# A change to a kernel

A Trainium2 kernel in raw Bass. Each change is traced through the code before it is run; then its result is given, and at the end why.

## The inputs

From the reference program:

~~~python
kernel_name = 'mk_perceiver_d1_seqx_r8_0be8db'
~~~

The reference program's inputs, by name, type and shape:

~~~text
x: float32 [1, 64, 512]
ctx_4096: float32 [1, 6272, 512]
L0_xattn_Wq: float32 [512, 4096]
L0_xattn_bq: float32 [4096]
L0_xattn_Wkv: float32 [512, 2048]
L0_xattn_bkv: float32 [2048]
L0_xattn_Wo: float32 [4096, 512]
L0_xattn_bo: float32 [512]
L0_attn_codes_attn: int32 [4, 512, 512]
L0_attn_scales_attn: float32 [4, 512, 8]
L0_attn_codes_gu: int32 [2, 1792, 512]
L0_attn_scales_gu: float32 [2, 1792, 8]
L0_attn_codes_down: int32 [512, 1792]
L0_attn_scales_down: float32 [512, 28]
L0_attn_lora_A_h: float32 [6, 16, 512]
L0_attn_lora_A_down: float32 [16, 1792]
L0_attn_lora_B_attn: float32 [4, 512, 16]
L0_attn_lora_B_gu: float32 [2, 1792, 16]
L0_attn_lora_B_down: float32 [512, 16]
L0_ffn_W_base: float32 [512, 512]
L0_ffn_b_base: float32 [512]
L0_ffn_enc0: float32 [32, 512]
L0_ffn_enc1: float32 [8, 512]
L0_ffn_coefs0: float32 [3, 512, 32]
L0_ffn_coefs1: float32 [3, 512, 8]
L0_ffn_mask0: bool [3, 512, 32]
L0_ffn_mask1: bool [3, 512, 8]
~~~

## The kernel

This version passes the check below. Parts that the changes do not touch are left out, as marked.

~~~python
from contextlib import ExitStack
import numpy as np
import concourse.bass as bass
from concourse import mybir
ALU = mybir.AluOpType
ACT = mybir.ActivationFunctionType
AX_X = mybir.AxisListType.X
F32 = mybir.dt.float32
F32R = mybir.dt.float32r
I32 = mybir.dt.int32
U16 = mybir.dt.uint16
U8 = mybir.dt.uint8
BF16 = mybir.dt.bfloat16
P = 128
HID = 512
KT = HID // P
TOK = 64
KEYS = 6272
D = 128
NKV = 8
G = 4
NH = NKV * G
ROWS = G * TOK
RT = ROWS // P
CT = 7
CHUNK = CT * P
NCH = KEYS // CHUNK
HALF = CHUNK // 2
SCALE = float(1.0 / np.sqrt(D))
FFN = 1792
FT = FFN // P
RANK = 16
R0, R1, NEXP = 32, 8, 3
RR = R0 + R1
QBLK = 64
NF4 = [-1.0, -0.6961928009986877, -0.5250730514526367, -0.39491748809814453, -0.28444138169288635,
       -0.18477343022823334, -0.09105003625154495, 0.0, 0.07958029955625534, 0.16093020141124725,
       0.24611230194568634, 0.33791524171829224, 0.44070982933044434, 0.5626170039176941,
       0.7229568362236023, 1.0]
TW = 512
def lines_above():
    return [(NF4[p + 1] - NF4[p], NF4[p] - (NF4[p + 1] - NF4[p]) * p) for p in (8, 10, 12, 14)]
def lines_below():
    slopes = [NF4[p] - NF4[p + 1] for p in (0, 2, 4)] + [(NF4[5] - NF4[7]) / 2.0]
    return [(a, -NF4[p] - a * p) for a, p in zip(slopes, (0, 2, 4, 6))]
LINES = lines_above() + lines_below()
ATT_TILES = 4 * KT
GU_COLS = 2 * FFN // TW
GU_TILES = KT * GU_COLS
NT = ATT_TILES + GU_TILES + FT
EXTRA = NT - NCH * NKV
PIECE = CHUNK // 4
PIECES = KT * (CHUNK // PIECE)
PT_TILES = 4
PLACES = 5
FIRST_WQ_PIECE = 5
# ... lines 57 to 66 stand in the diff
def split_matmuls(nc, out, hi, lo, rhi, rlo, start=True, stop=True):
    nc.tensor.matmul(out, hi, rhi, start=start, stop=False)
    nc.tensor.matmul(out, hi, rlo, start=False, stop=False)
    return nc.tensor.matmul(out, lo, rhi, start=False, stop=stop)
def wait_apart(eng, sem, value, passed):
    eng.wait_ge(sem, value)
    eng.sem_inc(passed, 1)
def perceiver_block(nc, x, ctx_t, wq, bq, wkv, bk, bv, wo, bo, codes, scales, lora_a, lora_a_down, lora_b,
                    lora_b_down, w_base, b_base, enc, coefs, mask, fourier, ident_in, out):
    with ExitStack() as top:
        def sem(name):
            return top.enter_context(nc.semaphore(name))
        where = {}
        def sb(stack, name, shape, dt):
            handle = stack.enter_context(nc.sbuf_tensor(name, shape, dt))
            where[name] = nc.sbuf_base - 4 * int(np.prod(shape[1:]))
            return handle
        def psum(stack, name, shape):
            return stack.enter_context(nc.psum_tensor(name, shape, F32))
        weights = nc.dram_tensor("expanded_weights", [NT - EXTRA, P, TW], F32).ap()
        ident = sb(top, "ident", [P, P], F32)
        acc = sb(top, "acc", [P, NKV, RT, D], F32)
        denom = sb(top, "denom", [P, NKV, RT], F32)
        mins = sb(top, "mins", [P, NKV, RT, 4], F32)
        bv_sb = sb(top, "bv_sb", [P, NKV], F32)
        phase1 = ExitStack()
        wkv_hi = sb(phase1, "wkv_hi", [P, KT, 2 * NKV * D], F32R)
        wkv_lo = sb(phase1, "wkv_lo", [P, KT, 2 * NKV * D], F32R)
        q_hi = sb(phase1, "q_hi", [P, NKV, ROWS], F32R)
        q_lo = sb(phase1, "q_lo", [P, NKV, ROWS], F32R)
        bk_sb = sb(phase1, "bk_sb", [P, NKV], F32)
        even_hi = sb(phase1, "ctx_even_hi", [P, KT, CHUNK], F32R)
        even_lo = sb(phase1, "ctx_even_lo", [P, KT, CHUNK], F32R)
        whole(nc, ctx_t, x, wq, bq, wkv, bk, bv, codes, scales, weights, wo, bo, lora_a, lora_a_down, lora_b, lora_b_down,
              w_base, b_base, enc, coefs, mask, fourier, ident_in, out, ident, acc, denom, mins, bk_sb, bv_sb, wkv_hi,
              wkv_lo, q_hi, q_lo, even_hi, even_lo, where, sem, sb, psum)
        phase1.close()
def whole(nc, ctx_t, x, wq, bq, wkv, bk, bv, codes, scales, weights, wo, bo, lora_a, lora_a_down, lora_b, lora_b_down,
          w_base, b_base, enc, coefs, mask, fourier, ident_in, out, ident, acc, denom, mins, bk_sb, bv_sb, wkv_hi,
          wkv_lo, q_hi, q_lo, even_hi, even_lo, where, sem, sb, psum):
    with ExitStack() as st:
        ctx_st = sb(st, "ctx_st", [P, PIECE], F32)
        ctx_hi = [even_hi, sb(st, "ctx_odd_hi", [P, KT, CHUNK], F32R)]
        ctx_lo = [even_lo, sb(st, "ctx_odd_lo", [P, KT, CHUNK], F32R)]
        v_hi = sb(st, "v_hi", [P, CT, 2 * D], F32R)
# ... lines 112 to 114 left out
        probs = sb(st, "probs", [P, RT, CHUNK], F32)
        pt_hi = sb(st, "pt_hi", [P, PT_TILES, ROWS], F32R)
        pt_lo = sb(st, "pt_lo", [P, PT_TILES, ROWS], F32R)
        probs_r = sb(st, "probs_r", [P, RT, CHUNK], F32R)
        ident_r = sb(st, "ident_r", [P, P], F32R)
        o_t = sb(st, "o_t", [P, ROWS], F32)
        small = sb(st, "drop_and_offsets", [P, RT + 4], F32)
        drop, offsets = small[:, 0:RT], small[:, RT:RT + 4]
        alpha = sb(st, "alpha", [P, 4, RT], F32)
        rowsum = sb(st, "rowsum", [P, 4, RT], F32)
# ... lines 125 to 137 left out
        alpha_ready, exp_ready, denom_scaled = sem("alpha_ready"), sem("exp_ready"), sem("denom_scaled")
        pt_psum, pt_rounded, pt_split = sem("pt_psum"), sem("pt_rounded"), sem("pt_split")
        o_psum, o_out, ot_psum, ot_added = sem("o_psum"), sem("o_out"), sem("ot_psum"), sem("ot_added")
# ... lines 141 to 145 left out
        probs_moved, ident_r_in = sem("probs_moved"), sem("ident_r_in")
        NB = NCH * NKV
# ... lines 148 to 182 left out
        RING_ODD = 6
# ... lines 184 to 187 left out
        GU_FIRST = ATT_TILES
# ... lines 189 to 197 left out
        def over(name, shape, place, skip=0):
            return nc.alloc_sbuf_tensor_at(name, shape, F32, offset=where[place] + skip)
# ... lines 200 to 206 left out
        x_in_sb = over("x_in_sb", [TOK, HID], "probs")
        xhat = over("xhat0", [TOK, HID], "probs", 4 * HID)
        stats0 = over("stats0", [TOK, 6], "probs", 8 * HID)
        mv0 = over("mv0", [TOK, 4], "probs", 8 * HID + 32)
# ... lines 211 to 218 left out
        def place_in_turn(place, tensors):
            got, skip = [], 0
            for name, shape in tensors:
                got.append(over(name, shape, place, skip))
# ... lines 223 to 238 left out
        bb_sb, lb_d, e_d, w_four, z2t = place_in_turn("probs", (
# ... lines 240 to 254 left out
        q_psum, q_out, q_turned, q_biased = sem("q_psum"), sem("q_out"), sem("q_turned"), sem("q_biased")
# ... lines 256 to 275 left out
        def tile_quarters(n):
# ... lines 277 to 279 left out
            pair, which = divmod(m - RING_ODD, 4)
            slab = ring_hi if which % 2 == 0 else ring_lo
            first = (which // 2 * NKV + 2 * pair) * D
            return slab[:, :, first:first + 2 * D]
        def last_use(m):
            if m < RING_ODD:
                return v_use(NCH - 2, NKV - 2, CT - 1)
            pair, which = divmod(m - RING_ODD, 4)
            if which < 2:
                return k_use(NCH - 1, 2 * pair, 1)
            return v_use(NCH - 1, 2 * pair, CT - 1)
# ... lines 291 to 294 left out
        def tile_number(n, j):
            tile = 2 * n - NH - (KT if n > FOUR[-1] else 0)
            pair, k = divmod((tile - GU_FIRST) // 2, KT)
            if tile >= GU_FIRST and pair < GU_PAIRS:
                return GU_FIRST + 2 * KT * pair + KT * j + k
# ... lines 300 to 309 left out
        def wkv_piece(slab, w):
            if w == 0 or w == SECOND_KEY:
                return slab[:, :, (w // NKV) * D:(w // NKV + 1) * D]
            first = (w % 2 * NKV + w // 2 * 2) * D
            return slab[:, :, first:first + 2 * D]
        def wkv_turn(w):
            return 2 if w == SECOND_KEY else w if w < 2 else w + 1
        FIRST_PARTS = ((0, 0, 1), (0, 1, 1), (1, 0, 2), (2, 0, 1), (2, 1, 1), (3, 0, 1), (3, 1, 1))
        FIRST_DONE = ((1, 2), (3, 3), (4, 5), (6, 7))
        def place_of(k):
            return 2 * (k % 2) + k // 2
        TURNS = ("z", "a", "y", "z2")
        def step(name):
            if name not in names:
                names[name] = sem(name)
            return names[name]
        block = st.enter_context(nc.Block())
        @block.sync
        def _(sp):
            def load_ctx(s, piece, first=False):
                if not first:
                    sp.wait_ge(ctx_split, PIECES * (s - 1) + piece)
                k, q = piece // 4, piece % 4
                sp.dma_start(ctx_st[:], ctx_t[s, k, :, q * PIECE:(q + 1) * PIECE]).then_inc(ctx_in, 16)
            def codes_of(n, first=False):
                if not first:
                    sp.wait_ge(code_narrow, n)
                sp.dma_start(code[:], codes[n]).then_inc(code_in, 16)
            def scales_of(n, first=False):
                if not first:
                    sp.wait_ge(scaled, n)
                for b in range(2):
                    sp.dma_start(scale[b * QBLK:(b + 1) * QBLK, :],
                                 scales[n, b].partition_broadcast(QBLK)).then_inc(scale_in, 16)
            def load_slot(n):
                if n >= WB:
                    old = n - WB
                    if old in SUMMED:
                        sp.wait_ge(step("qkv_summed"), max(1, old - SUMMED[0] - KT + 1))
                    else:
                        sp.wait_ge(w_used, old + 1 if old < SUMMED[0] else old + 1 - len(SUMMED))
                if WO_SLOTS <= n < SLOTS and n not in FOUR:
                    sp.wait_ge(weight_out, 16 * (tile_number(n, 1) + 1))
                for j in range(2):
                    sp.dma_start(tile_of(n, j), as_quarters(tile_source(n, j))).then_inc(w_in[n % WB], 16)
# ... lines 355 to 366 stand in the diff
                for n in range(first, end):
                    load_slot(n)
            def load_wq(h):
                if h >= 2:
                    sp.wait_ge(q_psum, h - 1)
                sp.dma_start(wq_sb[h % 2][:], wq[:, :, h * TW:(h + 1) * TW]).then_inc(wq_in[h % 2], 16)
            def load_wkv(w):
                sp.dma_start(wkv_piece(wkv_raw, w), wkv_piece(wkv, w)).then_inc(wkv_in[w], 16)
            sp.dma_start(x_in_sb[:], x).then_inc(x_in, 16)
            sp.dma_start(ctx_raw[:, 0], ctx_t[0, 0]).then_inc(first_in[0], 16)
            sp.dma_start(ident[:], ident_in).then_inc(ident_in_sb, 16)
            sp.dma_start(ctx_raw[:, 2], ctx_t[0, 2]).then_inc(first_in[2], 16)
            load_wq(0)
            load_wkv(1)
            load_wq(1)
            codes_of(0, True)
            scales_of(0, True)
            load_wq(2)
            for w in range(2, 4):
                load_wkv(w)
            codes_of(1)
            def chunk(s, last):
                for pair in range(NKV // 2):
                    n = NKV * s + 2 * pair
                    start = n == 0
                    def load(place):
                        piece = ctx_piece(s, pair, place)
                        if piece is not None:
                            load_ctx(s + 1, piece, start and piece == 0)
                    end = last and pair == NKV // 2 - 1
                    if start:
                        load_wq(3)
                        load(0)
                        codes_of(n + 2)
                        load_wq(4)
                        load(1)
# ... lines 403 to 415 stand in the diff
                        load_wkv(7)
                        tile_out(n + 1)
# ... lines 418 to 424 stand in the diff
                    tile_out(n)
                    scales_of(n + 1)
                    load(3)
                    if last:
                        ring_slots(2 * pair)
                    if last and pair == 0:
# ... lines 431 to 437 stand in the diff
                        ring_slots(2 * pair + 1)
                        for dst, src in rows:
                            sp.dma_start(dst, src).then_inc(rows_in, 16)
                        sp.wait_ge(step("lb_o_cleared"), 1)
                        for dst, src in smalls:
                            sp.dma_start(dst, src).then_inc(small_in, 16)
                        sp.wait_ge(scores_psum, 4 * NB)
                        for dst, src in gateds:
                            sp.dma_start(dst, src).then_inc(gated_in, 16)
                        for slot in range(WB, WB + 6):
                            load_slot(slot)
                        codes_of(n + 3)
                    tile_out(n + 1)
                    scales_of(n + 2)
                    if last and not end:
                        ring_slots(2 * pair + 1)
            chunk(0, False)
            for s in range(1, NCH - 1):
                chunk(s, False)
            chunk(NCH - 1, True)
            sp.wait_ge(pt_psum, 4 * NB)
            for slot in range(WB + 6, SLOTS):
                load_slot(slot)
            sp.wait_ge(step("lb_d_cleared"), 1)
            for dst, src in late:
                sp.dma_start(dst, src).then_inc(late_in, 16)
            for slot in range(SLOTS, ITEMS):
                load_slot(slot)
            sp.wait_ge(step("final"), 1)
            sp.dma_start(out[:, HALF_COLS[0]], res[LOWER, :]).then_inc(step("stored"), 16)
            sp.wait_ge(step("stored"), 32)
        @block.gpsimd
        def _(pool):
            def split_ctx(s, piece, half):
                n, k = PIECES * (s - 1) + piece, piece // 4
                keys = slice(piece % 4 * PIECE, (piece % 4 + 1) * PIECE)
                wait_apart(pool, ctx_rounded, n + 1, pool_passed)
                nc.gpsimd.tensor_tensor(ctx_lo[half][:, k, keys], ctx_st[:], ctx_hi[half][:, k, keys].bitcast(F32),
                                        ALU.subtract).then_inc(ctx_split, 1)
            def narrow(n, first=False):
                wait_apart(pool, code_in, 16 * (n + 1), pool_passed)
                if not first:
                    wait_apart(pool, act_lines, 4 * n, pool_passed)
                    wait_apart(pool, pool_lines, 4 * n, pool_passed)
                nc.gpsimd.tensor_copy(code16[:], code[:]).then_inc(code_narrow, 1)
# ... lines 483 to 497 left out
            def join(n):
# ... lines 499 to 507 left out
                place = slots[:, 3, :] if n < NB else extra[:, n - NB, :]
                nc.gpsimd.tensor_tensor(place, slots[:, 0, :], scale[:], ALU.mult).then_inc(scaled, 1)
# ... lines 510 to 518 left out
            def add_rowsum(i, h):
# ... lines 520 to 523 left out
                wait_apart(pool, exp_ready, 2 * i + 2, pool_passed)
# ... lines 525 to 537 left out
            def chunk(s, par, last):
                for pair in range(NKV // 2):
                    n = NKV * s + 2 * pair
                    def split(place):
                        piece = ctx_piece(s, pair, place)
                        if piece is not None:
                            split_ctx(s + 1, piece, 1 - par)
                    if s == 0 and pair == 2:
                        wait_apart(pool, q_split, NKV, pool_passed)
                        nc.gpsimd.memset(acc[:, NKV // 2:NKV], 0.0).then_inc(cleared, 1)
                    if last and pair == 1:
                        sum_coefs()
                    end = last and pair == NKV // 2 - 1
# ... lines 551 to 553 left out
                    add_rowsum(n, 2 * pair)
# ... lines 555 to 561 left out
                    add_rowsum(n + 1, 2 * pair + 1)
# ... lines 563 to 579 left out
            wait_apart(pool, pt_psum, 4 * NB, pool_passed)
# ... lines 581 to 592 left out
        def _(pe):
            def project_keys(place, half, h, c, k):
                cols = slice(h * D, (h + 1) * D)
                keys = slice(c * HALF, (c + 1) * HALF)
                m = split_matmuls(nc, place, wkv_hi[:, k, cols], wkv_lo[:, k, cols],
# ... lines 598 to 601 left out
            def turn_output(i):
                pe.wait_ge(o_out, i + 1)
                if i == 0:
                    pe.wait_ge(q_biased, NKV)
                else:
                    pe.wait_ge(ot_added, i)
                for r in range(RT):
                    m = nc.tensor.transpose(p_ot[:, r * D:(r + 1) * D], o_t[:, r * P:(r + 1) * P], ident[:])
                m.then_inc(ot_psum, 1)
            def turn_probs(i, c):
                if i < NB - 1:
                    pe.wait_ge(probs_moved, 32 * (i + 1))
                else:
                    pe.wait_ge(exp_ready, 2 * i + 2)
                if 4 * i + c >= 2:
                    pe.wait_ge(pt_split, 4 * i + c - 1)
                for t in range(2 * c, min(2 * c + 2, CT)):
                    for r in range(RT):
                        col = (t % 2) * ROWS + r * P
                        keys = slice(t * P, (t + 1) * P)
                        if i < NB - 1:
                            m = nc.tensor.transpose(p_t[:, c % 2, col:col + P].bitcast(F32R), probs_r[:, r, keys], ident_r[:])
                        else:
                            m = nc.tensor.transpose(p_t[:, c % 2, col:col + P], probs[:, r, keys], ident[:])
                m.then_inc(pt_psum, 1)
            def query_product(h):
                pe.wait_ge(wq_in[h % 2], 16 * (h // 2 + 1))
                if h >= LATE_QUERY:
                    pe.wait_ge(q_biased, h)
                elif h >= 1:
                    pe.wait_ge(q_out, h)
                for k in range(KT):
                    for i in range(2):
                        m = nc.tensor.matmul(query_place(h)[HALVES[i], :], xt[:, k], wq_sb[h % 2][:, k, HALF_COLS[i]],
                                             start=(k == 0), stop=(k == KT - 1))
                m.then_inc(q_psum, 1)
            def query_turn(h):
                pe.wait_ge(q_out, h + 1)
                if h >= 1:
                    pe.wait_ge(q_biased, h)
                for k in range(2):
                    m = nc.tensor.transpose(p_ot[:, ROWS + k * P:ROWS + (k + 1) * P], q_part[:, k * D:(k + 1) * D], ident[:])
                m.then_inc(q_turned, 1)
            def scores(i, h):
                if i < NKV:
                    pe.wait_ge(q_split, h + 1)
                for c in range(2):
                    use = kv_number["k", i - 1, c]
                    pe.wait_ge(kv_split, (LAST_KV if i == NB - 1 and c == 1 else use) + 1)
                    for r in range(RT):
# ... lines 652 to 655 left out
            def value_tile(i, h, half, t):
# ... lines 657 to 659 left out
                pair = h // 2 * 2
                cols = slice((NKV + pair) * D, (NKV + pair + 2) * D)
# ... lines 662 to 716 left out
            def turn_attention(h):
# ... lines 718 to 720 left out
                for r in range(RT):
                    m = nc.tensor.transpose(pb[h % 2][:, r * P:(r + 1) * P], acc[:, h, r, :], ident[:])
                m.then_inc(attn_turned, 1)
            def add_low_rank(bank, lhs, rhs):
                for i in range(2):
                    m = nc.tensor.matmul(bank[HALVES[i], 0:TW // 2], lhs, rhs[:, HALF_COLS[i]], start=False, stop=True)
                return m
            def project_out(h, half=None):
                pe.wait_ge(attn_t, h + 1)
                for g in range(0, G, 2) if half is None else (2 * half,):
                    stream(wo_psum, [ot[:, h, (g + j) * TOK:(g + j + 1) * TOK] for j in range(2)], h + g == 0,
                           h == NKV - 1 and g == G - 2)
            def next_keys(i, h, half, c):
                nh, nhalf = (h + 1, half) if h + 1 < NKV else (0, 1 - half)
                if c == 0:
                    pe.wait_ge(scores_out, 4 * i + 1)
                else:
                    pe.wait_ge(scores_out, 4 * i + 4)
                    pe.wait_ge(kv_split, kv_number["k", i, 1] - 1)
                for k in range(KT):
                    project_keys(k_place(h, c), nhalf, nh, c, k)
            def first_block(h, half):
                scores(0, h)
                query_product(1)
                pe.wait_ge(wkv_split, wkv_turn(1) + 1)
                for t in value_tiles(0):
                    if t == 0:
                        query_turn(1)
                    if t == 2:
                        query_product(2)
                    if t == 4:
                        query_turn(2)
                    if t == 5:
                        query_product(3)
                    value_tile(0, h, half, t)
                query_turn(3)
                query_product(4)
                pe.wait_ge(wkv_split, wkv_turn(SECOND_KEY) + 1)
                next_keys(0, h, half, 0)
                query_turn(4)
                query_product(5)
                next_keys(0, h, half, 1)
            def block_work(s, h, half):
                i = NKV * s + h
                scores(i, h)
                if i == 1:
# ... lines 767 to 773 stand in the diff
                    pe.wait_ge(wkv_split, wkv_turn((h + 1) // 2 * 2) + 1)
                if h + 1 == NKV:
# ... lines 776 to 782 stand in the diff
                if i > 2:
                    turn_output(i - 2)
                if s == 0 and h % 2 == 0:
                    pe.wait_ge(wkv_split, wkv_turn(h + 1) + 1)
# ... lines 787 to 799 stand in the diff
                i = NB - 1
                scores(i, NKV - 1)
                turn_probs(i - 1, 0)
                turn_probs(i - 1, 1)
                turn_output(i - 2)
                pe.wait_ge(scores_out, 4 * NB)
                turn_attention(0)
                turn_attention(1)
                project_out(0)
                weigh_values(i - 1, 0, SPLIT_TILE)
                turn_probs(i - 1, 2)
                turn_probs(i - 1, 3)
                project_out(1)
                weigh_values(i - 1, SPLIT_TILE, CT)
                turn_attention(2)
                turn_probs(i, 0)
                turn_attention(3)
                project_out(2)
                turn_output(i - 1)
                turn_probs(i, 1)
                turn_attention(4)
                project_out(3)
                weigh_values(i, 0, SPLIT_TILE)
                turn_probs(i, 2)
                turn_probs(i, 3)
                project_out(4)
            pe.wait_ge(cleared, 1)
            for _ in range(8):
                nc.tensor.matmul(p_t[:, 0, 0:2 * P], acc[:, 0, 0, :], acc[:, 0, :, :].rearrange("p r d -> p (r d)"),
                                 start=True, stop=True)
            pe.wait_ge(wkv_split, 1)
            for k in range(KT):
                for c in range(2):
                    pe.wait_ge(first_split, FIRST_DONE[k][c])
                    project_keys(k_place(NKV - 1, c), 0, 0, c, k)
                if k == 0:
                    pe.wait_ge(ident_in_sb, 16)
                    pe.wait_ge(xhat_ready, 1)
                    for kx in range(KT):
                        t = nc.tensor.transpose(p_ot[:, kx * TOK:(kx + 1) * TOK], xhat[:, kx * P:(kx + 1) * P],
                                                ident[0:TOK, 0:TOK])
                    t.then_inc(xt_psum, 1)
            pe.wait_ge(xt_ready, 1)
            query_product(0)
            query_turn(0)
# ... lines 845 to 861 left out
            turn_output(NB - 1)
# ... lines 863 to 963 left out
                if n == 3:
                    turn_gated(GU_PAIRS)
            low_down(0, FT - EXTRA)
            pe.wait_ge(step("h_t"), GU_STEPS)
            low_down(FT - EXTRA, FT).then_inc(step("low_d"), 1)
            pe.wait_ge(scaled, NT)
            for e in range(EXTRA):
                for i in range(2):
                    nc.tensor.matmul(down_psum[HALVES[i], 0:TW // 2], ht[:, FT - EXTRA + e],
                                     extra[:, e, HALF_COLS[i]], start=False, stop=False)
            pe.wait_ge(late_in, 16 * len(late))
            pe.wait_ge(step("e_d"), 1)
            add_low_rank(down_psum, e_d[:], lb_d[:]).then_inc(step("d_psum"), 1)
            mean_and_turn(1, xb)
            z2ts = [z2t[:, place_of(k)] for k in range(KT)]
            pe.wait_ge(step("copied"), TURNS.index("z2") + 1)
            for k in range(KT):
                for i in range(2):
                    m = nc.tensor.matmul(pb[RANK_BANK][i * TOK:i * TOK + RR, 0:TOK], en[:, k], z2ts[k], start=(k == 0),
                                         stop=(k == KT - 1))
            m.then_inc(step("low_f"), 1)
            swap_moments(1)
            for n in range(KT // 2):
                stream(wo_psum, z2ts[2 * n:2 * n + 2], n == 0)
            pe.wait_ge(step("e_f"), 1)
            pe.wait_ge(step("folded_out"), 1)
            for i in range(2):
                rank_rows = slice(i * TOK, i * TOK + RR)
                m = nc.tensor.matmul(wo_psum[HALVES[i], 0:TW // 2], e_f[rank_rows, :], w_four[rank_rows, :], start=False,
                                     stop=True)
            m.then_inc(step("f_psum"), 1)
        @block.scalar
        def _(act):
            def round_kv(use, dst, src, bias=None):
                act.wait_ge(kv_psum, use + 1)
                nc.scalar.activation(dst, src, ACT.Identity, bias=0.0 if bias is None else bias).then_inc(kv_rounded, 1)
            def round_keys(i, h, c):
                nh = (h + 1) % NKV
                round_kv(kv_number["k", i, c], k_hi[:, c * HALF:(c + 1) * HALF], k_place(h, c), bk_sb[:, nh:nh + 1])
            def round_values(i, t):
                round_kv(kv_number["v", i // 2, t], v_hi[:, t], p_kv[:, v_bank(i, t), 0:2 * D])
            def round_probs(i, c):
                act.wait_ge(pt_psum, 4 * i + c + 1)
                n, at = min(2, CT - 2 * c), 2 * c % PT_TILES
                nc.scalar.activation(pt_hi[:, at:at + n, :].rearrange("p t q -> p (t q)"),
                                     p_t[:, c % 2, 0:n * ROWS], ACT.Copy).then_inc(pt_rounded, 1)
            def output_out(i):
                act.wait_ge(o_psum, i + 1)
                nc.scalar.activation(o_t[:], p_o[:, 0:ROWS], ACT.Copy).then_inc(o_out, 1)
            def round_ctx(s, h, par, place):
                piece = ctx_piece(s, h // 2, place)
                if piece is None:
                    return
                if s == 0 and piece == FIRST_WQ_PIECE:
                    act.wait_ge(q_split, NKV)
                act.wait_ge(ctx_in, 16 * (PIECES * s + piece + 1))
                keys = slice(piece % 4 * PIECE, (piece % 4 + 1) * PIECE)
                nc.scalar.activation(ctx_hi[1 - par][:, piece // 4, keys], ctx_st[:], ACT.Copy).then_inc(ctx_rounded, 1)
            def lines(n, first=0, last=4):
                act.wait_ge(code_narrow, n + 1)
                for k, (j, slot) in enumerate(ACT_LINES[first:last], first):
                    if n >= 1:
                        if k < 3:
                            act.wait_ge(merged, 6 * (n - 1) + 3 + k)
                        else:
                            act.wait_ge(joined, n)
                    nc.scalar.activation(slots[:, slot, :], code16[:], ACT.Identity, bias=offsets[:, k:k + 1],
                                         scale=LINES[j][0]).then_inc(act_lines, 1)
            def load_table(function, place):
                nc.scalar.activation(spare[:, place:place + 1], ident[:, 0:1], function)
            def root(n):
                act.wait_ge(step("variance"), n + 1)
                nc.scalar.activation(mv[:, n, 3:4], mv[:, n, 2:3], ACT.Sqrt).then_inc(step("deviation"), 1)
            def divide(h):
                act.wait_ge(inverted, h + 1)
                act.wait_ge(ot_added, (NCH - 1) * NKV + h + 1)
                for r in range(RT):
                    m = nc.scalar.activation(acc[:, h, r, :], acc[:, h, r, :], ACT.Copy, scale=denom[:, h, r:r + 1])
                m.then_inc(divided, 1)
            def query_out(h):
                act.wait_ge(q_psum, h + 1)
                if h >= 1:
                    act.wait_ge(q_turned, h)
                nc.scalar.activation(q_part[:], query_place(h), ACT.Copy).then_inc(q_out, 1)
            def round_first(k, c, n):
                act.wait_ge(first_in[k], 16)
                keys = slice(c * HALF, (c + n) * HALF)
                nc.scalar.activation(even_hi[:, k, keys], ctx_raw[:, k, keys], ACT.Copy).then_inc(first_rounded, 1)
            def round_wkv(w):
                act.wait_ge(wkv_in[w], 16)
                nc.scalar.activation(wkv_piece(wkv_hi, w), wkv_piece(wkv_raw, w), ACT.Copy).then_inc(wkv_rounded, 1)
            def weigh(i, h, half, r):
                now = 0 if half else 3
                if r == 0:
                    act.wait_ge(max_ready, i + 1)
# ... lines 1059 to 1064 stand in the diff
                round_values(0, 0)
                weigh(0, 0, 0, 1)
                for t in range(1, CT):
# ... lines 1068 to 1073 stand in the diff
                        round_wkv(SECOND_KEY)
                    if t == 4:
                        round_wkv(2)
                query_out(4)
                round_keys(0, 0, 0)
                query_out(5)
                round_ctx(0, 0, 0, 1)
                round_keys(0, 0, 1)
                lines(1)
            def block_work(s, h, half, last):
                i = NKV * s + h
                if i >= 2:
# ... lines 1086 to 1100 stand in the diff
                    round_ctx(s, h, half, 3)
                for n, t in enumerate(value_tiles(i)[:SPLIT_TILE]):
                    round_values(i, t)
                    if n == 1 and i < NKV - 2:
                        round_wkv(h + 2)
                    elif n == 1:
                        lines(i + 1, 0, 1)
                    if n == 2:
                        lines(i + 1, 0 if i < NKV - 2 else 1, 2)
                    if h % 2 == 0 and n == 2:
                        round_ctx(s, h, half, 1)
                if i == 1:
                    lines(i + 1, 0, 2)
                round_keys(i, h, 1)
                if i == 1:
                    query_out(6)
                for t in value_tiles(i)[SPLIT_TILE:]:
                    round_values(i, t)
                round_ctx(s, h, half, 2 if h % 2 == 0 else 4)
                if last and h >= 2:
                    divide(h - 2)
                lines(i + 1, 2, 4)
            def last_block():
                i = NB - 1
                output_out(i - 2)
                round_probs(i - 1, 0)
                round_probs(i - 1, 1)
                weigh(i, NKV - 1, 0, 0)
                weigh(i, NKV - 1, 0, 1)
                round_probs(i - 1, 2)
                round_probs(i - 1, 3)
                divide(NKV - 3)
                output_out(i - 1)
                for c in range(2):
                    round_probs(i, c)
                divide(NKV - 2)
                for c in range(2, 4):
                    round_probs(i, c)
            act.dma_start(wkv_piece(wkv_raw, 0), wkv_piece(wkv, 0)).then_inc(wkv_in[0], 16)
            for k in (1, 3):
                act.dma_start(ctx_raw[:, k], ctx_t[0, k]).then_inc(first_in[k], 16)
            act.dma_start(wkv_piece(wkv_raw, SECOND_KEY), wkv_piece(wkv, SECOND_KEY)).then_inc(wkv_in[SECOND_KEY], 16)
            round_wkv(0)
            act.wait_ge(var_ready, 1)
            nc.scalar.activation(mv0[:, 3:4], mv0[:, 2:3], ACT.Sqrt).then_inc(std_ready, 1)
# ... lines 1146 to 1153 left out
            query_out(0)
# ... lines 1155 to 1182 left out
        def _(dve):
# ... lines 1184 to 1202 left out
            def add_output(i, h):
                dve.wait_ge(alpha_ready, i + 1)
                dve.wait_ge(ot_psum, i + 1)
                par = h % 4
                for r in range(RT):
# ... lines 1208 to 1210 left out
            def score_stats(i, h, half):
                now = 0 if half else 3
                if i > 0:
                    dve.wait_ge(probs_moved, 32 * i)
                for c in range(2):
                    for r in range(RT):
                        dve.wait_ge(scores_psum, 4 * i + 2 * c + r + 1)
                        nc.vector.tensor_scalar(probs[:, r, c * HALF:(c + 1) * HALF], s_place(h, c, r), -SCALE, None,
# ... lines 1219 to 1231 left out
            def merge(n, k):
# ... lines 1233 to 1236 left out
                elif k == 1:
                    dve.wait_ge(pool_lines, 4 * n + 2)
                    larger(2, 3)
                elif k == 2:
                    dve.wait_ge(merged, 6 * n + 2)
                    larger(0, 2)
                elif k == 3:
                    dve.wait_ge(act_lines, 4 * n + 4)
                    larger_or_zero(4, 5)
                elif k == 4:
# ... lines 1247 to 1301 left out
            def finish_query(h):
                dve.wait_ge(q_turned, h + 1)
                if h >= 1:
                    dve.wait_ge(q_split, h)
                for i in range(2):
                    m = nc.vector.tensor_tensor(q_f[:, i * P:(i + 1) * P].rearrange("p (k t) -> p k t", k=2),
                                                p_ot[:, ROWS:2 * ROWS].rearrange("p (k i t) -> p k i t", k=2, i=2)[:, :, i],
                                                bq_sb[:, G * h + 2 * i:G * h + 2 * i + 2].unsqueeze(2).broadcast_to(
                                                    [P, 2, TOK]), ALU.add)
                m.then_inc(q_biased, 1)
                dve.wait_ge(q_biased, h + 1)
                nc.vector.tensor_copy(q_hi[:, h], q_f[:]).then_inc(q_rounded, 1)
                dve.wait_ge(q_rounded, h + 1)
                nc.vector.tensor_tensor(q_lo[:, h], q_f[:], q_hi[:, h].bitcast(F32), ALU.subtract).then_inc(q_split, 1)
            def split_first(part, k, c, n):
                dve.wait_ge(first_rounded, part + 1)
                keys = slice(c * HALF, (c + n) * HALF)
                nc.vector.tensor_tensor(even_lo[:, k, keys], ctx_raw[:, k, keys], even_hi[:, k, keys].bitcast(F32),
                                        ALU.subtract).then_inc(first_split, 1)
            def split_wkv(w):
                dve.wait_ge(wkv_rounded, wkv_turn(w) + 1)
                nc.vector.tensor_tensor(wkv_piece(wkv_lo, w), wkv_piece(wkv_raw, w), wkv_piece(wkv_hi, w).bitcast(F32),
                                        ALU.subtract).then_inc(wkv_split, 1)
            def first_block():
                score_stats(0, 0, 0)
                for t in range(CT):
                    split_values(0, t)
                    if t < 6:
                        merge(0, t)
                    if t in (1, 3, 6):
                        finish_query({1: 1, 3: 2, 6: 3}[t])
                    if t == 3:
                        split_wkv(SECOND_KEY)
                    if t == 4:
                        split_wkv(2)
                split_keys(0, 0, 0)
                finish_query(4)
                split_keys(0, 0, 1)
            def block_work(s, h, half, last):
                i = NKV * s + h
                score_stats(i, h, half)
                split_probs(i - 1, 0)
                split_probs(i - 1, 1)
                merge(i, 0)
                if i == 1:
                    finish_query(5)
                merge(i, 1)
# ... lines 1349 to 1355 stand in the diff
                    split_wkv(3)
                if i == 6:
                    dve.wait_ge(cleared, 2)
                if i > 2:
                    add_output(i - 2, (h - 2) % NKV)
                if last and h >= 2:
                    invert(h - 2)
                tiles = value_tiles(i)[:SPLIT_TILE]
                for n in range(3):
                    if n < len(tiles):
                        split_values(i, tiles[n])
                    merge(i, 3 + n)
                if 1 < i < NKV - 2:
                    split_wkv(h + 2)
# ... lines 1370 to 1378 stand in the diff
            def last_block():
                i = NB - 1
                score_stats(i, NKV - 1, 0)
                split_probs(i - 1, 0)
                split_probs(i - 1, 1)
                attention_t(0)
                attention_t(1)
                add_output(i - 2, NKV - 3)
                invert(NKV - 3)
                merge(i, 0)
                merge(i, 1)
                split_probs(i - 1, 2)
                split_probs(i - 1, 3)
                merge(i, 2)
                merge(i, 3)
                attention_t(2)
                split_probs(i, 0)
                attention_t(3)
                add_output(i - 1, NKV - 2)
                invert(NKV - 2)
                split_probs(i, 1)
                attention_t(4)
                merge(i, 4)
                split_probs(i, 2)
                split_probs(i, 3)
                merge(i, 5)
            dve.wait_ge(x_in, 16)
            nc.vector.bn_stats(stats0[:], x_in_sb[:]).then_inc(ln_step, 1)
            dve.wait_ge(ln_step, 1)
            nc.vector.bn_aggr(mv0[:, 0:2], stats0[:]).then_inc(ln_step, 1)
            dve.wait_ge(ln_step, 2)
            nc.vector.tensor_scalar(mv0[:, 2:3], mv0[:, 1:2], EPS, None, ALU.add).then_inc(var_ready, 1)
            split_wkv(0)
            dve.wait_ge(std_ready, 1)
            nc.vector.reciprocal(mv0[:, 2:3], mv0[:, 3:4]).then_inc(ln_step, 1)
            dve.wait_ge(ln_step, 3)
            nc.vector.tensor_scalar(xhat[:], x_in_sb[:], mv0[:, 0:1], mv0[:, 2:3], ALU.subtract,
                                    ALU.mult).then_inc(xhat_ready, 1)
            for part, (k, c, n) in enumerate(FIRST_PARTS):
                split_first(part, k, c, n)
                if part == 2:
                    dve.wait_ge(xt_psum, 1)
                    nc.vector.tensor_copy(xt[:], p_ot[:, 0:KT * TOK].rearrange("p (k t) -> p k t", k=KT)).then_inc(
                        xt_ready, 1)
            dve.wait_ge(vecs_in, 48)
            for c in range(2):
                split_keys(-1, NKV - 1, c)
            finish_query(0)
# ... lines 1427 to 1594 left out
~~~

## The check

Each version is built for the chip and then run in the instruction-level simulator with its race detector on. The run must end, and the outputs must be finite and agree with the reference within bounds. A version can fail by a data race, a semaphore race, a deadlock, NaN or inf, wrong values, a read of memory that it has not written, or a refusal by the build. The simulator fills memory that was never written with NaN and refuses most reads of bytes that still belong to an earlier tile.

## Change 1, to the kernel above

~~~diff
--- before.py
+++ after.py
@@ -57,10 +57,10 @@
 def ctx_piece(s, pair, place):
     if s > 0:
         piece = PLACES * pair + place
-    elif pair == 0:
-        piece = (0, 1, PIECES, 2, 3)[place]
+    elif pair < 2:
+        piece = ((0, 1, PIECES, 2, 3), (4, PIECES, 5, 6, 7))[pair][place]
     else:
-        piece = PLACES * pair + place - 1
+        piece = PLACES * pair + place - 2
     return piece if piece < PIECES and s < NCH - 1 else None
 EPS = 1e-5
 HIGHEST = 3.0e38
@@ -355,12 +355,6 @@
             def tile_out(n):
                 sp.wait_ge(scaled, n + 1)
                 sp.dma_start(weights[n], slots[:, 3, :]).then_inc(weight_out, 16)
-            def move_probs(i):
-                if i > 0:
-                    sp.wait_ge(pt_psum, 4 * i)
-                for r in range(RT):
-                    sp.wait_ge(exp_ready, 2 * i + 1 + r)
-                    sp.dma_start(probs_r[:, r].bitcast(F32), probs[:, r]).then_inc(probs_moved, 16)
             def ring_slots(h):
                 first, end = AHEAD[h]
                 sp.wait_ge(kv_psum, max(last_use(m) for m in range(first, end)) + 1)
@@ -403,13 +397,11 @@
                         load_wq(5)
                         load_wkv(4)
                         load_wkv(5)
-                        move_probs(n)
                         tile_out(n)
                         scales_of(n + 1)
                         load_wq(6)
                         load_wq(7)
                         load(3)
-                        move_probs(n + 1)
                         codes_of(n + 3)
                         load(4)
                         load_wkv(6)
@@ -418,7 +410,6 @@
                         scales_of(n + 2)
                         continue
                     load(0)
-                    move_probs(n)
                     codes_of(n + 2)
                     load(1)
                     load(2)
@@ -431,7 +422,6 @@
                         for dst, src in ((co, coefs), (mk, mask)):
                             sp.dma_start(dst[:], src).then_inc(coef_in, 16)
                     if not end:
-                        move_probs(n + 1)
                         codes_of(n + 3)
                     load(4)
                     if end:
@@ -767,7 +757,7 @@
                     query_turn(5)
                     pe.wait_ge(ident_r_in, 16)
                 if i == 2:
-                    query_product(7)
+                    query_turn(6)
                 turn_probs(i - 1, 0)
                 turn_probs(i - 1, 1)
                 if s == 0 and h + 1 < NKV:
@@ -776,7 +766,7 @@
                     pe.wait_ge(ctx_split, PIECES * (s + 1))
                 next_keys(i, h, half, 0)
                 if i == 2:
-                    query_turn(7)
+                    query_product(7)
                 weigh_values(i - 1, 0, SPLIT_TILE)
                 turn_probs(i - 1, 2)
                 turn_probs(i - 1, 3)
@@ -787,13 +777,13 @@
                 for t in value_tiles(i)[:SPLIT_TILE]:
                     value_tile(i, h, half, t)
                 if i == 2:
-                    turn_output(0)
+                    query_turn(7)
                 next_keys(i, h, half, 1)
                 if i == 1:
                     query_product(6)
                 weigh_values(i - 1, SPLIT_TILE, CT)
-                if i == 1:
-                    query_turn(6)
+                if i == 2:
+                    turn_output(0)
                 for t in value_tiles(i)[SPLIT_TILE:]:
                     value_tile(i, h, half, t)
             def last_block():
@@ -1059,6 +1049,12 @@
                     nc.scalar.activation(alpha[:, h % 4, :], drop, ACT.Exp).then_inc(alpha_ready, 1)
                 nc.scalar.activation(probs[:, r, :], probs[:, r, :], ACT.Exp, bias=mins[:, h, r, now:now + 1],
                                      scale=-1.0, accum_out=rowsum[:, h % 4, r:r + 1]).then_inc(exp_ready, 1)
+            def move_probs(i):
+                if i > 0:
+                    act.wait_ge(pt_psum, 4 * i)
+                act.wait_ge(exp_ready, 2 * i + 2)
+                for r in range(RT):
+                    act.dma_start(probs_r[:, r].bitcast(F32), probs[:, r]).then_inc(probs_moved, 16)
             def first_block():
                 query_out(1)
                 weigh(0, 0, 0, 0)
@@ -1068,6 +1064,8 @@
                     if t in (2, 5):
                         query_out(2 if t == 2 else 3)
                     round_values(0, t)
+                    if t == 1:
+                        move_probs(0)
                     if t == 2:
                         round_ctx(0, 0, 0, 0)
                     if t == 3:
@@ -1086,15 +1084,16 @@
                     output_out(i - 2)
                 round_probs(i - 1, 0)
                 round_probs(i - 1, 1)
-                if i == 2:
-                    query_out(7)
                 weigh(i, h, half, 0)
                 weigh(i, h, half, 1)
                 round_keys(i, h, 0)
                 if h % 2 == 0:
                     round_ctx(s, h, half, 0)
+                if i == 2:
+                    query_out(7)
                 round_probs(i - 1, 2)
                 round_probs(i - 1, 3)
+                move_probs(i)
                 if i == 1:
                     round_wkv(3)
                 if h % 2 == 1:
@@ -1349,7 +1348,7 @@
                 split_keys(i, h, 0)
                 merge(i, 2)
                 if i == 2:
-                    finish_query(7)
+                    finish_query(6)
                 split_probs(i - 1, 2)
                 split_probs(i - 1, 3)
                 if i == 1:
@@ -1370,9 +1369,8 @@
                 for t in tiles[3:]:
                     split_values(i, t)
                 split_keys(i, h, 1)
-                if i == 1:
-                    finish_query(6)
                 if i == 2:
+                    finish_query(7)
                     add_output(0, 0)
                 for t in value_tiles(i)[SPLIT_TILE:]:
                     split_values(i, t)
~~~

### Trace

1. The hunks in order:
   - `ctx_piece`: for s=0, pair 1 becomes 4, none, 5, 6, 7, and later pairs `PLACES * pair + place - 2`. It drives `ctx_st`, `ctx_in`, `ctx_rounded` and `ctx_split`.
   - SP: `move_probs` and its four calls go (`probs`, `probs_r`, waits on `pt_psum` and `exp_ready`).
   - PE block 2: `query_turn(6)` comes first, `query_product(7)` follows `next_keys(2,…,0)`, `query_turn(7)` precedes `next_keys(2,…,1)`, and `turn_output(0)` follows the second `weigh_values`. PE block 1 loses `query_turn(6)`. Touched: `p_ot`, `o_t`, `q_part`, `q_*`.
   - ACT: a `move_probs` on its own DMA queue, called in `first_block` at t=1 and after `round_probs(i-1,3)`. `query_out(7)` moves after `round_ctx` place 0.
   - DVE: `finish_query(6)` goes into block 2, and `finish_query(7)` goes to just before `add_output(0, 0)`.

2. Pieces. `PIECES` = 4·(896/224) = 16. New s=0 order: 0,1,–,2,3 | 4,–,5,6,7 | 8..12 | 13,14,15,16→None,None. Each of 0..15 occurs once and in order, so `sp.wait_ge(ctx_split, PIECES * (s - 1) + piece)` and `ctx_in` 16·(piece+1) keep their counts. PE waits `ctx_split` 16 at h=7; reached.

3. Does piece 5 hang? ACT rounds it at the end of block 2 and waits `q_split` 8 there. DVE reaches `finish_query(7)` after `split_keys(2,…,1)`, which needs ACT's `round_keys(2,…,1)`, earlier on ACT. `query_turn(7)` needs `q_out` 8 from `query_out(7)`, also earlier. No cycle.

4. Moving probs. For i=1 ACT waits `pt_psum` 4 (all turns of block 0 have read `probs_r`) and `exp_ready` 4 (both exps complete, so the DMA does not read ahead of the ACT pipeline), then adds 32. PE waits `probs_moved` 64 for block 1; DVE waits 64 before `score_stats(2)` overwrites `probs`. The next pair is issued only after `pt_psum` 8, which follows PE's wait for 64, so the 64 cannot be met by later increments. Block 54 is the last to move; block 55 turns `probs` directly. ACT-issued DMA is HWDGE per the Trainium skill, and source and destination have the same dtype through the bitcast, so no cast arises.

5. Does `move_probs(0)` come too early? It has no `pt_psum` wait, but it follows two exps and waits `exp_ready` 2. Any earlier overlay on `probs_r` stands in left-out lines, so that is not decided here. The SP removal also takes out ordering for overlays; the printed loads keep their own waits (`scores_psum`, `lb_o_cleared`, `kv_psum`).

6. Queries in blocks 1 and 2. `query_product(6)` in block 1; `query_out(6)` waits `q_psum` 7 and `q_turned` 6. Block 2: `query_turn(6)` waits `q_out` 7 and `q_biased` 6. DVE `finish_query(6)` follows `split_keys(2,…,0)`, whose keys PE projects before `query_product(7)`. If 7 ≥ `LATE_QUERY`, PE waits `q_biased` 7, which DVE can give. `query_out(7)` waits `q_turned` 7, so `q_part` is free. `query_turn(7)` waits `q_out` 8 and `q_biased` 7. No cycle and no stale `q_part`.

7. Could `query_product(7)` collide in PSUM with `weigh_values(1, 0, SPLIT_TILE)`, which now follows it with no `q_out` wait? `query_place` is left out. `query_product(6)` already stands in front of a `weigh_values` that way, and the late wait is on `q_biased`, the reader of `p_ot`; this points to `p_ot`, not `p_o`. In `p_ot`, `turn_output(0)` waits `q_biased` 8, so DVE and ACT have both left the bank. Nothing printed makes a fault here.

8. `o_t`. ACT writes it in `output_out(i)`, whose only wait is `act.wait_ge(o_psum, i + 1)`. PE reads it in `turn_output(i)`. What keeps `output_out(i)` off `o_t` until `turn_output(i-1)` has read it? In a middle block, i=10, PE runs `turn_output(8)` and then `weigh_values(9, SPLIT_TILE, CT)`, which completes output 9 and so must raise `o_psum` to 10. `output_out(9)` waits for 10, so it follows the read. MATMULs complete in order per the Trainium skill, so the increment covers the transposes.

9. In block 2 after the change PE runs `weigh_values(1, SPLIT_TILE, CT)` and only then `turn_output(0)`. `o_psum` reaches 2 before the transposes that read output 0. ACT block 3 opens with `output_out(1)`, waiting just `o_psum` 2. The order of step 8 is gone unless ACT waits for something later on PE.

10. Candidates on ACT between the two. The tail of block 2 is `value_tiles(2)[SPLIT_TILE:]`, where a `kv_psum` wait would follow `turn_output(0)`. Is that tail empty? Pairs hold 7 tiles, shared by an even and an odd block. For i≥3 odd, ACT's `lines` at n=1 and n=2 need three tiles in the first slice, so even blocks have at most four. DVE's `for t in tiles[3:]` has use only if `SPLIT_TILE` ≥ 4, which fits `PT_TILES = 4` and `weigh_values(…, 0, SPLIT_TILE)` running before slots are refilled. The tail loop is used by block 54, since `last_block` makes no value tiles and block 54 must make all seven; `LAST_KV` in `scores` agrees. So block 2 has tiles 0..3 and an empty tail. The definitions are left out, so this is inference; a tile in the tail would supply the order.

11. Remaining ACT waits. `round_ctx` place 2 (piece 5): `q_split` 8, which `finish_query(7)` gives before `add_output(0, 0)`; that says nothing about `turn_output(0)`. `lines(3, 2, 4)`: `code_narrow` 4, `merged` 17 and `joined` 3. DVE issues all merges of block 2 before `finish_query(7)`, so they do not follow `ot_psum` either. ACT never waits `ot_psum`; its `ot_added` wait is only in `divide`, in the last chunk. None orders the write.

12. Other consequences. `add_output(0, 0)` waits `ot_psum` 1, and `turn_output(1)` in block 3 waits `ot_added` 1; both are met. From block 3 on, `turn_output(i-2)` again stands before the second `weigh_values`, so the gap is the one pair: `turn_output(0)` reading against `output_out(1)` writing.

13. Weighing. Pieces, DMA counts and query chains close. The open fault is the write-after-read on `o_t`: PE's transposes of output 0 and ACT's copy of output 1 have no wait between them if block 2's tail is empty, which the tile counts indicate. A race detector flags that whatever the timing. The forecast is a data race, with doubt left for the unprinted `value_tiles` and `SPLIT_TILE`.

Verdict before the run: it fails with a data race (chance of passing: 23 in 100).

### Result

The version failed with a data race.

~~~text
RaceCondition: Single-core race (core 0)
WRITE(o_t) without proper synchronization with prior op READ(o_t) which is PE instruction #427, but this WRITE is only synchronized with PE instructions through #426.
Prior Instruction I-3792 :  PE Matmult wait:S[q_biased]>=8 out=[dt.float32@p_ot_set:[[512, 128], [1, 128]]] in=[dt.float32@ident_set:[[128, 128], [1, 128]], dt.float32@o_t_set:[[256, 128], [1, 128]]] start_tensor_calc=True stop_tensor_calc=True is_transpose=True tile_size=(128, 128) tile_position=(0, 0) 
Current Instruction I-11912 : ACT Activation wait:S[o_psum]>=2 out=[dt.float32@o_t_set:[[256, 128], [1, 256]]] in=[dt.float32@p_o_set:[[512, 128], [1, 256]], 0, 1, 0] func=ActivationFunctionType.Copy  update:S[o_out]++1
~~~

## Trying a fix

Steps 8 to 10 found this: PE #427 is the transpose of `o_t` in `turn_output(0)`, while ACT I-11912, `output_out(1)`, waits only `o_psum` 2, which covers PE through #426. `turn_output(0)` must again precede the second `weigh_values`, yet follow `next_keys(2,…,1)`, on which its `q_biased` 8 depends.

~~~diff
--- before.py
+++ after.py
@@ -782,7 +782,7 @@
                 if i == 1:
                     query_product(6)
-                weigh_values(i - 1, SPLIT_TILE, CT)
                 if i == 2:
                     turn_output(0)
+                weigh_values(i - 1, SPLIT_TILE, CT)
                 for t in value_tiles(i)[SPLIT_TILE:]:
                     value_tile(i, h, half, t)
~~~

`o_psum` 2 now follows the transposes of output 0, so `output_out(1)` cannot overtake them. The new risk is a deadlock: PE holds the second `weigh_values` until `q_biased` 8. `finish_query(7)` needs `query_turn(7)` and the keys from `next_keys(2,…,1)`, both earlier on PE, and no printed wait before it needs output 1. A later fault of the moved DMAs over left-out overlays could still show; passing is likely. Chance of passing: 86 in 100.

The patched version passed the check.

The run confirms that the moved call cures the fault, with no deadlock or second fault in the check; the patched version was not run on a chip. The cause's "must again precede" is too strong: a wait in `output_out` for a count raised after the read would also order the write. That `q_biased` 8 depends on `next_keys(2,…,1)` rests partly on the left-out `split_keys`. The second `weigh_values` loses its freedom to run before `q_biased` 8.

## Why change 1 failed

The deciding rule comes from the code and the message: a write on another engine must be ordered, by its own wait or through an earlier one, after the read of the old contents. Before the change `turn_output(0)` stood ahead of the second `weigh_values`, so the wait on `o_psum` covered the read too.

The Trainium skill's overview says that engines run in parallel, synchronized only through semaphores. A chip could therefore turn output 1 in place of output 0; this was not run.

The trace in hindsight. Steps 8 and 9 decided it: they name the buffer, the two instructions and the insufficient wait.

Step 10 rested on left-out lines: it inferred that block 2's value tail is empty. The result bears this out as far as ordering goes, since no later `kv_psum` wait covered the read. Step 7's reading of `query_place` was also a guess from unprinted lines, and step 5 left overlays on `probs_r` open. The patched version keeps both of those parts of the change, and the check found no fault in either place.

To carry over. When a reader is moved later on its own engine past the instruction whose semaphore releases the buffer's next writer, check that the writer is still ordered after the read, by that wait or by another.
